# Three-layer relational graph convolution with edge weights, residuals and layer normalisation

A Trainium2 kernel in raw Bass, and a series of changes to it. Each change is traced through the code, then its result is given.

Each of three layers walks 782 tiles of up to 128 edges in 391 pairs: gpsimd gathers source rows into `xg`, the tensor engine forms edge weights in PSUM, vector multiplies them in and scalar applies the ReLU. `collect` then multiplies each tile by its selector matrix into a `pA` bank, and vector adds the result into `acc`; layer 0 also collects the counts that give the mean factors. Node blocks are interleaved with the pairs at the steps in `starts`: a block is transposed, multiplied by the root and relation weights in `mix`, and finished on vector, and in the last layer on scalar too, before sync stores it. Every engine runs its own unrolled step loop, and hand-counted semaphores order engines, PSUM banks and ring slots. A flag computed at the start chooses between this `fast` path and a `general` one.

## The inputs

The reference program's inputs, by name, type and shape:

~~~text
x: float32 [6250, 256]
src: int32 [100000]
dst: int32 [100000]
edge_attr_32: float32 [100000, 32]
edge_type_3: int32 [100000]
L0_gnn_weights: float32 [3, 3, 256, 256]
L0_gnn_roots: float32 [3, 256, 256]
L0_gnn_biases: float32 [3, 256]
L0_gnn_edge_w: float32 [32, 256]
L0_gnn_edge_b: float32 [256]
~~~

## The kernel

This version passes the check below. Parts that the changes do not touch are left out, as marked.

~~~python
import concourse.bass as bass
from concourse import mybir
from contextlib import ExitStack
def head_tile(g):
    return 4 * g + 2 if g < 195 else 0
def quad(j):
    return (j - 2) // 4 if j >= 2 else 195
def plan():
    rest = [g for g in range(195) if not 7 <= g < 22]
    order = [rest[i // 2] if i % 2 == 0 else rest[-1 - i // 2] for i in range(len(rest))]
    order += list(range(7, 22)) + [195]
    place = [4 * order.index(quad(j)) + j - head_tile(quad(j)) for j in range(782)]
    def tile(node, way):
        u = min(1.0, max(0.0, node / 6250.0)) ** 0.5
        return min(782.0, max(0.0, 781.25 * u + way * 6 * (100000 * u * (1 - u)) ** 0.5 / 128))
    spans = [(int(tile(128 * k - 32, -1)) if k else 0, min(782, int(tile(128 * (k + 1), 1)) + 1)) for k in range(49)]
    ready = sorted((max(place[a:b]) // 2 + 3, k) for k, (a, b) in enumerate(spans))
    starts, last = [], -4
    for i, (q, k) in enumerate(ready):
        q = max(q, last + 6)
        q += q % 2 if q < 390 else 0
        starts.append(q)
# ... lines 23 to 45 left out
def gnn_program(nc, x_in, src, dst, edge_attr, edge_type, weights, roots, biases, edge_w, edge_b,
                src_t, dst_t, typ_t, head, head7, head4, due, out):
    F32, F32R, BF16, I32 = mybir.dt.float32, mybir.dt.float32r, mybir.dt.bfloat16, mybir.dt.int32
    ALU = mybir.AluOpType
    ACT = mybir.ActivationFunctionType
    AX = mybir.AxisListType
    DVE = mybir.EngineType.DVE
    N, E, D, R, L = 6250, 100000, 256, 3, 3
    NT = 782
    LAST = E - 128 * (NT - 1)
    NP = NT // 2
    CH = 7
    CL = NT - 128 * (CH - 1)
    WN = 32
    WK = WN * R
    ACC = N * R + WK
    NB = 49
    NLAST = N - 128 * (NB - 1)
    NG = NQ = 196
    XR, SR, TR, AR = 12, 8, 3, 6
    XB, XT, TB = 4, 2, 4
    PAD = 1000000
    BR = 196
    HW = 12
    HIGH = -4096
    x1 = nc.dram_tensor("x1", (N, D), F32).ap()
    x2 = nc.dram_tensor("x2", (N, D), F32).ap()
    attr_t = nc.dram_tensor("attr_t", (NG, 64, 512), F32).ap()
    HR = 128 * R * NB
    sums = nc.dram_tensor("sums", (HR + 128, D), F32).ap()
    xs = [x_in, x1, x2, out]
    order, _, _, blocks, starts, first = plan()
    def rows(k):
        return 128 if blocks[k] < NB - 1 else NLAST
    def tiles_of(g):
        return 4 if g < NG - 1 else NT - 4 * (NG - 1)
    def ring(l, i, depth, per):
        n = l * per + i
        return n % depth, n // depth + 1
    ctx = ExitStack()
    with ctx:
        def sb(name, shape, dt=F32):
            return ctx.enter_context(nc.sbuf_tensor(name, shape, dt))
        def sem(name):
            return ctx.enter_context(nc.semaphore(name))
        def sems(name, n):
            return [sem(f"{name}{i}") for i in range(n)]
# ... lines 93 to 99 left out
        S = sb("S", [128, SR, WK])
        at = sb("at", [128, TR, 512], F32R)
        hs = sb("hs", [128, 3, 4, 64])
        W = sb("W", [128, 8, D])
# ... lines 104 to 136 left out
        HZ = (128 * R * NB + 128) // 2 * D // 128
# ... lines 138 to 141 left out
        for i, k in enumerate(later):
            clear_step[max(1 + i, 2 * reach[k] - 12)] = k
        assert early == [0, 1, 2, 3] + list(range(early[4], NB)) and len(clear_step) == len(later)
        assert all(P0 >= 384 * 4 and P0 + 4 * NT + 2 * D <= 384 * early[4] for k in early)
        assert [clear_step[q] for q in sorted(clear_step)] == later
        assert all(q < 2 * reach[k] for q, k in clear_step.items())
        def cleared(q):
            return 2 + sum(2 * reach[k] <= q for k in later)
        def columns(k):
            return 384 * k, 384 * k + 384 if k < NB - 1 else ACC
        bank = [ctx.enter_context(nc.psum_tensor(f"bank{i}", [128, 512], F32)) for i in range(8)]
        pE = bank[0:2]
        pA = bank[2:4]
        pT = bank[4]
        pH = bank[5]
        steps_of = bank[5][:, 0:148]
        pD = bank[6:8]
        s_cst, s_id, s_zc, s_one, s_ez = (sem(n) for n in ("s_cst", "s_id", "s_zc", "s_one", "s_ez"))
        s_src, s_dst, s_typ, s_ew, s_due = (sem(n) for n in ("s_src", "s_dst", "s_typ", "s_eww", "s_due"))
        s_hd, s_br = sem("s_hd"), sem("s_br")
        s_pf, s_pt, s_pc, s_wsb = (sem(n) for n in ("s_pf", "s_pt", "s_pc", "s_wsb"))
        s_ch = sem("s_ch")
        s_z0 = sem("s_z0")
        s_flag = sem("s_flag")
        s_g = sems("s_g", XR)
        s_e, s_m, s_r, s_S, s_sc, s_acc = (sem(n) for n in ("s_e", "s_m", "s_r", "s_S", "s_sc", "s_acc"))
        s_an = sems("s_an", 3)
        s_hi, s_lo, s_tr, s_atc = sem("s_hi"), sem("s_lo"), sem("s_tr"), sem("s_atc")
        s_ao = sems("s_ao", TR)
        s_at = sems("s_at", TR)
        s_oh, s_ob, s_cn, s_cm, s_inv, s_df = (sem(n) for n in (
            "s_oh", "s_ob", "s_cn", "s_cm", "s_inv", "s_df"))
        s_w = sem("s_w")
        s_xl = sems("s_xl", XB)
        s_x0 = sems("s_x0", 2)
        s_xt, s_xc, s_d0, s_d1, s_f0, s_f1, s_nm, s_z = (sem(n) for n in (
            "s_xt", "s_xc", "s_d0", "s_d1", "s_f0", "s_f1", "s_nm", "s_z"))
        s_rd, s_ax = sem("s_rd"), sem("s_ax")
        s_dc = sems("s_dc", TB)
        s_st, s_sq, s_no = sem("s_st"), sem("s_sq"), sem("s_no")
        s_dm, s_d2, s_hz = sem("s_dm"), sem("s_d2"), sem("s_hz")
        s_xo = sems("s_xo", TB)
        producers = {"load": ("sync", 16), "swdge0": ("gpsimd", 16), "swdge1": ("gpsimd", 16),
                     "swdge2": ("gpsimd", 16), "pool": ("gpsimd", 1), "act": ("scalar", 1),
# ... lines 186 to 188 left out
        block = ctx.enter_context(nc.Block())
        def uses(l, i, depth, per):
            return len(range(i, l * per, depth))
        def tile(n):
            return head_tile(order[n // 4]) + n % 4
        short = order.index(quad(NT - 1))
        def attrs(g):
            return 16 * (g // 3 + 1) + (16 if g % 3 == short % 3 and g >= short else 0)
        def starting(q, lag):
            return [k for k in range(NB) if starts[k] + lag == q]
        def wide(l, k):
            return l == 0 and k < NB - 4 and starts[k + 1] - starts[k] >= 6
        def turn_step(k):
            return starts[k] - (2 if k < NB - 1 else 7)
        def mix_step(l, k, m):
            if m == 0 and k == NB - 1:
                return NP - 2
            return starts[k] + (2 * m if wide(l, k) else 1 + m)
        def products(k, m):
            b = pD[m // 2] if k < NB - 1 else (pT, pT, pE[0], pE[1])[m]
            return b[0:rows(k), 256 * (m % 2):256 * (m % 2) + 256]
        def acc_by(k):
            return min(NT, 2 * (starts[k] - 2))
        def slot(l, j):
            return 4 * ((l * NQ + j // 4) % (SR // 4)) + j % 4
        end = starts[-1] + 16
        G_x, G_sum = xg[:, 0, :], xg[:, 3, :]
        G_w, G_at = xg[0:33, 1, :], xg[0:33, 2, 0:128]
# ... lines 217 to 223 left out
        G_T = t[:, 0:4, :].rearrange("p a (b c) -> p (a b) c", c=128)
        G_t, G_x0, G_xb = xT[:, 0, :], xT[:, 1, :], xblk[:, 0, :]
        G_pk, G_pc = bank[0][:, 256:384], pH[:, 0:147]
        def start_steps():
            return [
# ... lines 229 to 249 left out
        def col(a, i):
            return a[:, i:i + 1] if isinstance(i, int) else a[:, bass.ds(i, 1)]
# ... lines 252 to 298 left out
        def count_steps():
            return [
                ("dve", lambda e, i: e.tensor_scalar(inv[:, :], inv[:, :], 1.0, None, ALU.max)),
                ("dve", lambda e, i: e.reciprocal(inv[:, :], inv[:, :])),
            ]
        def turn_all(e, n):
            for h in range(2):
                e.transpose(bank[0][:, 128 * h:128 * h + n], G_xb[0:n, 128 * h:128 * h + 128], ident[0:n, 0:n])
            for m in range(2, 8):
                ins = e.transpose(bank[m // 4][:, 128 * (m % 4):128 * (m % 4) + 128],
                                  G_h[:, m // 2 - 1, 128 * (m % 2):128 * (m % 2) + 128], ident[:, :])
            return ins
        def mix_all(e, n):
            for m in range(4):
                for h in range(2):
                    ins = e.matmul(pD[m // 2][0:n, 256 * (m % 2):256 * (m % 2) + 256], G_T[:, 2 * m + h, 0:n],
                                   W[:, 2 * ((m - 1) % 4) + h, :], start=(h == 0), stop=(h == 1))
            return ins
# ... lines 317 to 351 left out
        def general(eng, name):
            done = dict.fromkeys(producers, 0)
            last = [None]
            def phase(steps, i0=0, times=1):
# ... lines 356 to 367 left out
                if producers[steps[0][0]][0] == name and last[0]:
                    eng.wait_ge(s_gen[last[0]], done[last[0]])
                if mine and times == 1:
                    issue(i0, 0)
# ... lines 372 to 377 left out
            if name == "sync":
                eng.wait_ge(s_z0, 2)
                eng.wait_ge(s_pc, 3)
                eng.wait_ge(s_atc, 1)
                for i in range(XR):
                    eng.wait_ge(s_g[i], 16)
# ... lines 384 to 394 left out
                phase(node_steps(l, 128), 0, NB - 1)
                phase(node_steps(l, NLAST), NB - 1)
            if name == "sync":
                eng.wait_ge(s_gen["load"], done["load"])
                for l in range(L):
                    eng.wait_ge(s_gen[f"swdge{l}"], done[f"swdge{l}"])
                for i in range(TB):
                    eng.sem_inc(s_xo[i], 16 * uses(L, i, TB, NB))
        def both(eng, name, fast):
            eng.wait_ge(s_flag, 2)
            late = eng.value_load(flag[0:1, 0:1], min_val=0, max_val=128 * 128 * CH + 128 * CH)
            with eng.If(late == 0):
                fast()
            with eng.Else():
                general(eng, name)
        @block.sync
        def _(eng):
# ... lines 412 to 423 left out
            def load_attr(g):
                if g >= 3:
                    eng.wait_ge(s_tr, g - 2)
                a, n = 128 * head_tile(order[g]), tiles_of(g) - (g == short)
                if g == short:
                    eng.wait_ge(s_hz, 1)
                    eng.dma_start(hs[0:LAST, g % 3, 3, 32:64], edge_attr[128 * (NT - 1):E, :]).then_inc(s_an[g % 3], 16)
                eng.dma_start(hs[:, g % 3, 0:n, 32:64], edge_attr[a:a + 128 * n, :]
                              .rearrange("(j p) d -> p j d", p=128)).then_inc(s_an[g % 3], 16)
            def keep_attr(g):
                w = 128 * tiles_of(g)
                eng.wait_ge(s_atc, g + 1)
                eng.dma_start(attr_t[g, :, 0:w], at[0:64, g % TR, 0:w].bitcast(F32)).then_inc(s_ao[g % TR], 16)
            def reload_attr(l, g):
                G = l * NG + g
                eng.wait_ge(s_e, l * NP + 2 * max(0, g - TR + 1))
                w = 128 * tiles_of(g)
                eng.dma_start(at[0:64, G % TR, 0:w].bitcast(F32), attr_t[g, :, 0:w]).then_inc(s_at[G % TR], 16)
            def load_x(l, k):
                K, n = NB * l + k, rows(k)
                if K >= XB:
                    eng.wait_ge(s_rd, K - XB + 1)
                eng.dma_start(xblk[0:n, K % XB, :], xs[l][128 * blocks[k]:128 * blocks[k] + n, :]).then_inc(s_xl[K % XB], 16)
            def load_x0(k):
                n = rows(k)
                if k >= 2:
                    eng.wait_ge(s_ax, k - 1)
                eng.dma_start(x0b[0:n, k % 2, :], x_in[128 * blocks[k]:128 * blocks[k] + n, :]).then_inc(s_x0[k % 2], 16)
            def store(l, k):
                K, n = NB * l + k, rows(k)
                if l < L - 1:
                    eng.wait_ge(s_rd, K + 1)
                else:
                    eng.wait_ge(s_no, k + 1)
                eng.dma_start(xs[l + 1][128 * blocks[k]:128 * blocks[k] + n, :], t[0:n, K % TB, :]).then_inc(s_xo[K % TB], 16)
            for g in range(3):
                load_attr(g)
            def fast():
                for l in range(L):
                    late = (13, 9, 15)[l]
                    for q in range(-4, end):
                        if l == 0 and q % 2 == 0:
                            if 3 <= q // 2 + 4 < NG:
                                load_attr(q // 2 + 4)
                            if 0 <= q // 2 < NG:
                                keep_attr(q // 2)
                        if l and q % 2 == 0 and q // 2 + 2 < NG:
                            reload_attr(l, q // 2 + 2)
                        if q == 0:
                            for i in range(TB if l else 0):
                                eng.wait_ge(s_xo[i], 16 * uses(l, i, TB, NB))
                            if l == 0:
                                load_weights(l)
                            for k in range(XB):
                                load_x(l, k)
                            if l == L - 1:
                                load_x0(0)
                                load_x0(1)
                        if q == 8 and l:
                            load_weights(l)
                        for k in starting(q, 8 if l else 12):
                            if k + XB < NB:
                                load_x(l, k + XB)
                        for k in starting(q, 9):
                            if l == L - 1 and k + 2 < NB:
                                load_x0(k + 2)
                        for k in starting(q, late):
                            store(l, k)
                    if l == 0:
                        for i in range(TR):
                            eng.wait_ge(s_ao[i], 16 * uses(1, i, TR, NG))
            both(eng, "sync", fast)
            for i in range(TB):
                eng.wait_ge(s_xo[i], 16 * uses(L, i, TB, NB))
        @block.gpsimd
        def _(eng):
            eng.memset(p_ew, 0.0).then_inc(s_ez, 1)
            eng.memset(zcol[:, :], 0.0).then_inc(s_zc, 1)
            eng.memset(hs[:, short % 3, 3, 32:64], 0.0).then_inc(s_hz, 1)
            eng.memset(ident[:, :], 0.0).then_inc(s_id, 1)
            eng.wait_ge(s_id, 1)
            eng.affine_select(out=ident[:, :], in_=ident[:, :], compare_op=ALU.not_equal, fill=1.0,
                              base=0, pattern=[[-1, 128]], channel_multiplier=1).then_inc(s_id, 1)
            eng.iota(iota[:, :], [[1, 148]], base=-1, channel_multiplier=0,
                     allow_small_or_imprecise_dtypes=True).then_inc(s_cst, 1)
            eng.memset(ones[:, :], 1.0).then_inc(s_cst, 1)
            eng.memset(mask[:, :], HIGH).then_inc(s_cst, 1)
            eng.memset(eps[:, :], 1e-5).then_inc(s_cst, 1)
            eng.memset(diff[:, :], 0.0).then_inc(s_df, 1)
            for i, (fill, b) in enumerate(((0.5, 0), (-0.5, 1), (0.5, -127))):
                eng.wait_ge(s_df, i + 1)
                eng.affine_select(out=diff[:, :], in_=diff[:, :], compare_op=ALU.not_equal, fill=fill,
                                  base=b, pattern=[[-1, 128]], channel_multiplier=1).then_inc(s_df, 1)
            def gather(l, j):
                n = l * NT + j
                if n >= XR:
                    eng.wait_ge(s_sc, 2 * ((n - XR) // 2 + 1))
                eng.indirect_dma_start(
                    out=xg[:, n % XR, :], out_offset=None, in_=xs[l],
                    in_offset=bass.IndirectOffsetOnAxis(ap=idx[:, tile(j):tile(j) + 1], axis=0)).then_inc(s_g[n % XR], 16)
            eng.wait_ge(s_src, 16)
            for j in range(XR):
                gather(0, j)
            def fast():
                for l in range(L):
                    if l:
                        for i in range(TB):
                            eng.wait_ge(s_xo[i], 16 * uses(l, i, TB, NB))
                    for j in range(0 if l else XR, NT):
                        gather(l, j)
            both(eng, "gpsimd", fast)
        @block.scalar
        def _(eng):
# ... lines 537 to 543 left out
            def clear(a, b):
                eng.activation(acc[:, :, a:b], zcol[:, 0:1].unsqueeze(2).to_broadcast([128, 2, b - a]),
                               ACT.Copy).then_inc(s_z0, 1)
            def high(g):
                eng.wait_ge(s_an[g % 3], attrs(g))
                eng.activation(hs[:, g % 3, :, 0:32].bitcast(F32R), hs[:, g % 3, :, 32:64], ACT.Copy).then_inc(s_hi, 1)
            def attr_copy(g):
                w = 128 * tiles_of(g)
                eng.wait_ge(s_tr, g + 1)
                if g >= TR:
                    eng.wait_ge(s_e, 2 * (g - TR + 1))
                    eng.wait_ge(s_ao[g % TR], 16 * (g // TR))
                eng.activation(at[0:64, g % TR, 0:w], pT[0:64, 0:w], ACT.Copy).then_inc(s_atc, 1)
            eng.wait_ge(s_zc, 1)
            clear(0, 384 * 4)
# ... lines 559 to 561 left out
            def root(k):
                par, n = k % 2, rows(k)
                eng.wait_ge(s_st, k + 1)
                eng.activation(sd[0:n, par, :], mv[0:n, par, 1:2], ACT.Sqrt, bias=eps[0:n, :]).then_inc(s_sq, 1)
            def norm(k):
                K, par, n = NB * (L - 1) + k, k % 2, rows(k)
                eng.wait_ge(s_nm, k + 1)
                eng.activation(t[0:n, K % TB, :], t[0:n, K % TB, :], ACT.Identity, scale=rs[0:n, par, :],
                               bias=nm[0:n, par, :]).then_inc(s_no, 1)
            def fast():
                for l in range(L):
                    for q in range(-6, end):
                        Q = l * NP + q
                        if 0 <= q < NP:
                            eng.wait_ge(s_m, Q + 1)
                            v = xg[:, (2 * Q) % XR:(2 * Q) % XR + 2, :]
                            eng.activation(v, v, ACT.Relu).then_inc(s_r, 1)
                        if l == 0 and q % 2 == 0 and 1 <= (q + 2) // 2 < NG:
                            attr_copy((q + 2) // 2)
                        for k in [k for k in range(NB) if q == turn_step(k) + 1]:
                            K, n = NB * l + k, rows(k)
                            eng.wait_ge(s_xt, K + 1)
                            if K >= XT:
                                eng.wait_ge(s_d0, K - XT + 1)
                            eng.activation(xT[:, K % XT, :].rearrange("p (h n) -> p h n", h=2)[:, :, 0:n],
                                           pT[:, 0:256].rearrange("p (h n) -> p h n", h=2)[:, :, 0:n],
                                           ACT.Copy).then_inc(s_xc, 1)
                        if l == 0 and q % 2 == 0 and 1 <= (q + 6) // 2 < NG:
                            high((q + 6) // 2)
                        if l == 0 and 0 <= q + 1 < NP:
                            for j in (2 * q + 2, 2 * q + 3):
                                if j == 0:
                                    eng.wait_ge(s_pc, 2)
                                if j >= AR:
                                    eng.wait_ge(s_sc, j - AR + 1)
                                eng.activation(oh_a[:, j % AR, :], iota[:, 1:129], ACT.Sign,
                                               bias=lo[:, tile(j):tile(j) + 1]).then_inc(s_oh, 1)
                        if l == 0 and q in clear_step:
                            clear(*columns(clear_step[q]))
                        if l < L - 1:
                            for k in starting(q, 5 if l else 7):
                                eng.wait_ge(s_d1, NB * l + k + 1)
                                a, b = columns(blocks[k])
                                eng.activation(acc[:, :, a:b], zcol[:, 0:1].unsqueeze(2)
                                               .to_broadcast([128, 2, b - a]), ACT.Copy).then_inc(s_z, 1)
                        else:
                            for k in starting(q, 11):
                                root(k)
                            for k in starting(q, 14):
                                norm(k)
            both(eng, "scalar", fast)
        @block.tensor
        def _(eng):
            eng.wait_ge(s_id, 2)
            eng.wait_ge(s_pf, 1)
            eng.wait_ge(s_cst, 2)
            eng.matmul(bank[1][0:1, 510:511], bad[:, 0:1], ones[:, :], start=True, stop=False)
            eng.matmul(bank[1][0:1, 510:511], bad[:, 1:2], ones[:, :], start=False, stop=True).then_inc(s_pt, 1)
            turned = [0]
            def attr_turn(g):
                eng.wait_ge(s_lo, g + 1)
                eng.wait_ge(s_atc, g)
                eng.wait_ge(s_xc, turned[0])
                for i in range(tiles_of(g)):
                    last = eng.transpose(pT[0:64, 128 * i:128 * i + 128], hs[:, g % 3, i, :], ident[:, :])
                last.then_inc(s_tr, 1)
            attr_turn(0)
            eng.wait_ge(s_wsb, 2)
            eng.wait_ge(s_one, 1)
            def edge_weights(l, q):
                Q = l * NP + q
                g = q // 2
                sl, times = ring(l, g, TR, NG)
                if q % 2 == 0:
                    if l == 0:
                        eng.wait_ge(s_atc, g + 1)
                    else:
                        eng.wait_ge(s_at[sl], 16 * (times - uses(1, sl, TR, NG)))
                if Q >= 2:
                    eng.wait_ge(s_m, Q - 1)
                if l and q == 0:
                    eng.wait_ge(s_f0, NB * l)
                    eng.wait_ge(s_f1, NB * l)
                for i in range(2):
                    c = 256 * (q % 2) + 128 * i
                    for p in range(2):
                        last = eng.matmul(pE[Q % 2][:, 256 * i:256 * i + 256], at[:, sl, c:c + 128],
                                          wsb[:, p, :], start=(p == 0), stop=(p == 1))
                last.then_inc(s_e, 1)
            def collect(l, q):
                V = l * NP + q
                eng.wait_ge(s_r, V + 1)
                if V >= 2:
                    eng.wait_ge(s_acc, 2 * (V - 1))
                eng.wait_ge(s_S, q // 2 + 1 + l * NQ)
                if l == 0:
                    eng.wait_ge(s_ob, q // 2 + 1)
                    eng.wait_ge(s_oh, 2 * V + 2)
                    for i in range(2):
                        eng.matmul(pA[V % 2][:, 384:384 + HW], oh_a[:, (2 * V + i) % AR, :],
                                   oh_b[:, slot(l, 2 * q + i), :], start=(i == 0), stop=(i == 1))
                for i in range(2):
                    n = 2 * V + i
                    for h in range(2):
                        last = eng.matmul(pA[V % 2][:, 192 * i + 96 * h:192 * i + 96 * h + 96],
                                          xg[:, n % XR, 128 * h:128 * h + 128], S[:, slot(l, 2 * q + i), :],
                                          start=True, stop=True)
                    last.then_inc(s_sc, 1)
            def count(k):
                V = starts[k]
                eng.wait_ge(s_acc, min(NT - 2, 2 * (V - 1)))
                if k == 0:
                    eng.wait_ge(s_df, 4)
                else:
                    eng.wait_ge(s_inv, 2 * k - 1)
                eng.wait_ge(s_cn, min(NP, starts[k] - 1))
                eng.matmul(pA[V % 2][:, 400:403], diff[:, :], cnt[:, 3 * blocks[k]:3 * blocks[k] + 3],
                           start=True, stop=True).then_inc(s_cm, 1)
            def turn_x(l, k):
                K, n = NB * l + k, rows(k)
                eng.wait_ge(s_xl[K % XB], 16 * (K // XB + 1))
                if K:
                    eng.wait_ge(s_xc, K)
                if l == 0:
                    eng.wait_ge(s_atc, min(NG, turn_step(k) // 2 + 2))
                    turned[0] += 1
                for h in range(2):
                    last = eng.transpose(pT[:, 128 * h:128 * h + n], xblk[0:n, K % XB, 128 * h:128 * h + 128],
                                         ident[0:n, 0:n])
                last.then_inc(s_xt, 1)
            def mix(l, k, m):
                K, n = NB * l + k, rows(k)
                o = products(k, m)
                if k == NB - 1 and m == 0:
                    eng.wait_ge(s_atc, NG)
                if k == NB - 1 and m == 2:
                    eng.wait_ge(s_m, (l + 1) * NP)
                if m == 0:
                    eng.wait_ge(s_xc, K + 1)
                if m == 0 and 0 < k < NB - 1:
                    eng.wait_ge(s_f0, K)
                if m == 0:
                    if k == 0:
                        eng.wait_ge(s_w, 80 * (l + 1))
                if m == 1:
                    eng.wait_ge(s_acc, l * NT + acc_by(k))
                if m == 2 and 0 < k < NB - 1:
                    eng.wait_ge(s_f1, K)
                for h in range(2):
                    r = m - 1
                    a = (acc[:, h, 384 * blocks[k] + r:384 * blocks[k] + r + 3 * (n - 1) + 1:3] if m
                         else xT[:, K % XT, 128 * h:128 * h + n])
                    last = eng.matmul(o, a, W[:, 2 * (r % 4) + h, :], start=(h == 0), stop=(h == 1))
                if m % 2:
                    last.then_inc(pair_done[m // 2], 1)
                elif k == NB - 1:
                    last.then_inc(s_d2 if m else s_dm, 1)
            pair_done = [s_d0, s_d1]
            def fast():
                for l in range(L):
                    for q in range(-3, end):
                        if 0 <= q + 1 < NP:
                            edge_weights(l, q + 1)
                        if l == 0:
                            for k in starting(q, 1):
                                count(k)
                        if 0 <= q - 1 < NP:
                            collect(l, q - 1)
                        for k in range(NB):
                            for m in range(R + 1):
                                if q == mix_step(l, k, m):
                                    mix(l, k, m)
                        if l == 0 and q % 2 and 1 <= (q + 3) // 2 < NG:
                            attr_turn((q + 3) // 2)
                        for k in range(NB):
                            if q == turn_step(k):
                                turn_x(l, k)
            both(eng, "tensor", fast)
        @block.vector
        def _(eng):
            chain = [0]
            def link(ins):
                chain[0] += 1
                ins.then_inc(s_ch, 1)
                eng.wait_ge(s_ch, chain[0])
            def split(g):
                raw, high = hs[:, g % 3, :, 32:64], hs[:, g % 3, :, 0:32]
                eng.wait_ge(s_hi, g + 1)
                eng.tensor_tensor(raw, raw, high, ALU.subtract).then_inc(s_lo, 1)
            eng.memset(at[64:128, :, :].bitcast(F32), 1.0).then_inc(s_one, 1)
            link(eng.memset(cnt[:, :], 0.0))
            eng.wait_ge(s_dst, 16)
# ... lines 754 to 775 left out
            eng.wait_ge(s_pt, 1)
            eng.tensor_copy(flag[:, :], bank[1][0:1, 510:511]).then_inc(s_flag, 1)
            link(eng.tensor_scalar(lo[:, :].bitcast(I32), p_dst, 127, None, ALU.bitwise_and))
            eng.tensor_scalar(lo[:, :], lo[:, :].bitcast(I32), -1.0, 0.5, ALU.mult, ALU.add).then_inc(s_pc, 1)
# ... lines 780 to 783 left out
            eng.wait_ge(s_wsb, 2)
            def selectors(l, q):
                j, w = 2 * q, min(4, NT - 2 * q)
                c = tile(j)
                at4 = slot(l, j)
                if l or j >= SR:
                    eng.wait_ge(s_sc, l * NT + (j - 4 if j >= SR else 0 if j else -2))
                eng.tensor_tensor(S[:, at4:at4 + w, :], steps_of[:, 1:WK + 1].unsqueeze(1).to_broadcast([128, w, WK]),
                                  kr[:, c:c + w].unsqueeze(2).to_broadcast([128, w, WK]),
                                  ALU.is_equal).then_inc(s_S, 1)
                if l == 0:
                    f = 3 * first[quad(c)]
                    eng.tensor_tensor(oh_b[:, at4:at4 + w, :],
                                      steps_of[:, 1 + f:1 + f + HW].unsqueeze(1).to_broadcast([128, w, HW]),
                                      hb[:, c:c + w].unsqueeze(2).to_broadcast([128, w, HW]),
                                      ALU.is_equal).then_inc(s_ob, 1)
            def add_sums(l, q, i):
                V = l * NP + q
                n = 2 * V + i
                if l == 0 and i == 0 and (q == 0 or cleared(q) > cleared(q - 1)):
                    eng.wait_ge(s_z0, cleared(q))
                eng.wait_ge(s_sc, 2 * V + 2)
                if n:
                    eng.wait_ge(s_acc, n)
                a = acc[:, :, bass.ds(bases.pop(2 * q + i), WK)]
                eng.tensor_tensor(a, a, pA[V % 2][:, 192 * i:192 * i + 192]
                                  .rearrange("p (h w) -> p h w", h=2), ALU.add).then_inc(s_acc, 1)
            def block_ops(l, k):
                K, n = NB * l + k, rows(k)
                i = K % TB
                tt = t[0:n, i, :]
                def wait_own():
                    eng.wait_ge(s_dc[i], steps[i])
                def op(ins):
                    steps[i] += 1
                    ins.then_inc(s_dc[i], 1)
                def mean(r):
                    m = r + 1
                    return eng.scalar_tensor_tensor(tt, products(k, m),
                                                    inv[0:n, 3 * blocks[k] + r:3 * blocks[k] + r + 1],
                                                    tt, ALU.mult, ALU.add)
                def first():
                    if k < NB - 1:
                        eng.wait_ge(s_d0, K + 1)
                    else:
                        eng.wait_ge(s_dm, l + 1)
                    eng.wait_ge(s_xo[i], 16 * (K // TB))
                    op(eng.tensor_tensor(tt, products(k, 0), bias[0:n, :], ALU.add))
                def mean0():
                    wait_own()
                    if k == NB - 1:
                        eng.wait_ge(s_d0, K + 1)
                    eng.wait_ge(s_inv, 2 * min(K + 1, NB))
                    mean(0).then_inc(s_f0, 1)
                def mean1():
                    eng.wait_ge(s_f0, K + 1)
                    if k < NB - 1:
                        eng.wait_ge(s_d1, K + 1)
                    else:
                        eng.wait_ge(s_d2, l + 1)
                    op(mean(1))
                def mean2():
                    wait_own()
                    if k == NB - 1:
                        eng.wait_ge(s_d1, K + 1)
                    mean(2).then_inc(s_f1, 1)
                def residual():
                    eng.wait_ge(s_f1, K + 1)
                    if l == L - 1 and k == NB - 1:
                        eng.wait_ge(s_ax, k + 1)
                    eng.scalar_tensor_tensor(tt, tt, 0.0, xblk[0:n, K % XB, :], ALU.max, ALU.add).then_inc(s_rd, 1)
                def add_x():
                    eng.wait_ge(s_rd, K + 1)
                    eng.wait_ge(s_x0[k % 2], 16 * (k // 2 + 1))
                    eng.tensor_tensor(tt, tt, x0b[0:n, k % 2, :], ALU.add).then_inc(s_ax, 1)
                def join():
                    eng.wait_ge(s_xc, K + 1)
                    eng.wait_ge(s_x0[k % 2], 16 * (k // 2 + 1))
                    v = xblk[0:n, K % XB, :]
                    eng.tensor_tensor(v, v, x0b[0:n, k % 2, :], ALU.add).then_inc(s_ax, 1)
                def stats():
                    if k < NB - 1:
                        eng.wait_ge(s_ax, k + 1)
                    else:
                        eng.wait_ge(s_rd, K + 1)
                    op(eng.bn_stats(bst[0:n, k % 2, :], tt))
                def aggr():
                    wait_own()
                    if k >= 2:
                        eng.wait_ge(s_sq, k - 1)
                    eng.bn_aggr(mv[0:n, k % 2, :], bst[0:n, k % 2, :]).then_inc(s_st, 1)
                def pause():
                    pass
                def recip():
                    eng.wait_ge(s_sq, k + 1)
                    if k >= 2:
                        eng.wait_ge(s_no, k - 1)
                    op(eng.reciprocal(rs[0:n, k % 2, :], sd[0:n, k % 2, :]))
                def shift():
                    wait_own()
                    eng.wait_ge(s_st, k + 1)
                    eng.scalar_tensor_tensor(nm[0:n, k % 2, :], mv[0:n, k % 2, 0:1], -1.0, rs[0:n, k % 2, :],
                                             ALU.mult, ALU.mult).then_inc(s_nm, 1)
                ops = [first, mean0, mean1, mean2, residual]
                if k == NB - 1 and l < L - 1:
                    return [first], [mean0, mean1, mean2, residual]
                if k == NB - 1:
                    return [join, first], [mean0, mean1, mean2, residual, stats, aggr, recip, shift]
                if wide(l, k):
                    return [o for f in ops for o in (f, pause)]
                return ops if l < L - 1 else ops + [add_x, stats, aggr, pause, recip, shift]
            def add_counts(q):
                f = 3 * first[quad(tile(2 * q))]
                if q == NP - 1:
                    eng.wait_ge(s_sc, NT)
                eng.wait_ge(s_cn, q)
                eng.wait_ge(s_cm, sum(p - 1 <= q for p in starts))
                eng.tensor_tensor(cnt[:, f:f + HW], cnt[:, f:f + HW], pA[q % 2][:, 384:384 + HW],
                                  ALU.add).then_inc(s_cn, 1)
            def count_ops(k, i):
                v = inv[:, 3 * blocks[k]:3 * blocks[k] + 3]
                if i == 0:
                    eng.wait_ge(s_cm, k + 1)
                    eng.tensor_scalar(v, pA[starts[k] % 2][:, 400:403], 1.0, None, ALU.max).then_inc(s_inv, 1)
                else:
                    eng.wait_ge(s_inv, 2 * k + 1)
                    eng.reciprocal(v, v).then_inc(s_inv, 1)
            steps = [0] * TB
            bases = {}
            def fast():
                for l in range(L):
                    todo = {}
                    for q in range(-6, end):
                        Q = l * NP + q
                        if 0 <= q < NP and q % 2 == 0:
                            w, c = min(4, NT - 2 * q), tile(2 * q)
                            row, c = 32 * ((c + 2) // BR), (c + 2) % BR
                            _, vals = nc.values_load_multi_w_load_instructions(
                                brow[row:row + 1, c:c + w], engines=[DVE], min_val=0, max_val=R * (N - 1),
                                skip_runtime_bounds_check_because="three times a node's number")
                            bases.update({2 * q + i: v for i, v in enumerate(vals)})
                        if 0 <= q < NP:
                            for i in range(2):
                                n = 2 * Q + i
                                eng.wait_ge(s_g[n % XR], 16 * (n // XR + 1))
                            eng.wait_ge(s_e, Q + 1)
                            v = xg[:, (2 * Q) % XR:(2 * Q) % XR + 2, :]
                            eng.tensor_tensor(v, v, pE[Q % 2][:, :].rearrange("p (i d) -> p i d", i=2),
                                              ALU.mult).then_inc(s_m, 1)
                        if q == 2 and l:
                            eng.wait_ge(s_z, NB * l)
                        if q == NP:
                            assert not todo
                            early_ops, final_ops = block_ops(l, NB - 1)
                            for f in early_ops:
                                f()
                        if q == NP + 1 and l == 0:
                            add_counts(q - 2)
                        if 0 <= q - 2 < NP:
                            add_sums(l, q - 2, 0)
                        if 0 <= q < NP and q % 2 == 0:
                            selectors(l, q)
                        if l == 0 and q % 2 and 1 <= (q + 6) // 2 < NG:
                            split((q + 6) // 2)
                        for k in list(todo):
                            todo[k].pop(0)()
                            if not todo[k]:
                                del todo[k]
                        for k in range(NB):
                            if q == starts[k] + 2 and k < NB - 1:
                                todo[k] = block_ops(l, k)
                        if l == 0:
                            for i, lag in ((0, 2), (1, 3)):
                                for k in starting(q, lag):
                                    if k < NB - 1:
                                        count_ops(k, i)
                            if 0 <= q - 2 < NP - 1:
                                add_counts(q - 2)
                        if 0 <= q - 2 < NP:
                            add_sums(l, q - 2, 1)
                        if q == NP + 1:
                            if l == 0:
                                count_ops(NB - 1, 0)
                                count_ops(NB - 1, 1)
                            for f in final_ops:
                                f()
            both(eng, "vector", fast)
_INS = ["x", "src", "dst", "edge_attr_32", "edge_type_3", "L0_gnn_weights", "L0_gnn_roots", "L0_gnn_biases",
        "L0_gnn_edge_w", "L0_gnn_edge_b"]
def kernel(**inputs):
    import numpy as _np
    import concourse.bacc as _bacc
# ... lines 976 to 979 left out
    for name in _INS:
        a = _np.ascontiguousarray(inputs[name])
        arrays[f"in_{name}_dram"] = a
        args.append(nc.dram_tensor(f"in_{name}_dram", a.shape, _mybir.dt.from_np(a.dtype), kind="ExternalInput").ap())
    def given(name, a):
        a = _np.ascontiguousarray(a)
        arrays[f"in_{name}_dram"] = a
        args.append(nc.dram_tensor(f"in_{name}_dram", a.shape, _mybir.dt.from_np(a.dtype), kind="ExternalInput").ap())
    def turned(a, pad):
        a = _np.ascontiguousarray(a)
        full = _np.full((128 * 782,), pad, a.dtype)
        full[0:a.size] = a
        return full.reshape(782, 128).T
# ... lines 993 to 1001 left out
    out = nc.dram_tensor("out_0_dram", (6250, 256), _mybir.dt.float32, kind="ExternalOutput").ap()
# ... lines 1003 to 1006 left out
~~~

## The check

Each version is built for the chip and then run in the instruction-level simulator with its race detector on. The run must end, and the outputs must be finite and agree with the reference within bounds. A version can fail by a data race (a PSUM bank conflict among them), a semaphore race, a deadlock, NaN or inf, wrong values, a read of memory that it has not written, or a refusal by the build. The simulator fills memory that was never written with NaN and refuses most reads of bytes that still belong to an earlier tile.

## Change 1, to the kernel above

~~~diff
--- before.py
+++ after.py
@@ -199,7 +199,7 @@
         def wide(l, k):
             return l == 0 and k < NB - 4 and starts[k + 1] - starts[k] >= 6
         def turn_step(k):
-            return starts[k] - (2 if k < NB - 1 else 7)
+            return starts[k] - (2 if k < NB - 1 else 8)
         def mix_step(l, k, m):
             if m == 0 and k == NB - 1:
                 return NP - 2
@@ -398,8 +398,6 @@
                 eng.wait_ge(s_gen["load"], done["load"])
                 for l in range(L):
                     eng.wait_ge(s_gen[f"swdge{l}"], done[f"swdge{l}"])
-                for i in range(TB):
-                    eng.sem_inc(s_xo[i], 16 * uses(L, i, TB, NB))
         def both(eng, name, fast):
             eng.wait_ge(s_flag, 2)
             late = eng.value_load(flag[0:1, 0:1], min_val=0, max_val=128 * 128 * CH + 128 * CH)
@@ -492,9 +490,9 @@
                     if l == 0:
                         for i in range(TR):
                             eng.wait_ge(s_ao[i], 16 * uses(1, i, TR, NG))
+                for i in range(TB):
+                    eng.wait_ge(s_xo[i], 16 * uses(L, i, TB, NB))
             both(eng, "sync", fast)
-            for i in range(TB):
-                eng.wait_ge(s_xo[i], 16 * uses(L, i, TB, NB))
         @block.gpsimd
         def _(eng):
             eng.memset(p_ew, 0.0).then_inc(s_ez, 1)
~~~

The last block's `turn_step` moves from seven to eight steps before its start, and the closing `s_xo` waits move into the sync engine's `fast`, while `general` drops its `s_xo` increments. Two things are to be checked: whether the `s_atc` wait in `turn_x` covers the copy of every `attr_turn` issued into `pT` before it, and whether each path still ends only after its output stores land.

Tile 1 is placed last, at 781, so the last start is 781 // 2 + 3 = 393 and `turn_step(48)` becomes 385, the only odd turn step. At tensor step 385 of layer 0 the loop issues `attr_turn((q + 3) // 2)`, which is `attr_turn(194)`, and right after it `turn_x(0, 48)`. The copy that empties `pT` for group 194 raises `s_atc` to 195. `turn_x` waits for `turn_step(k) // 2 + 2` = 192 + 2 = 194, which covers the groups through 193 and not 194. Its `s_xc` wait for 48 names block 47's copy, which scalar issues well before `attr_copy(194)` at its step 386.

So the block transposes write `pT[:, 0:256]` while `attr_copy(194)` may still be reading `pT[0:64, 0:w]`: the same bank and overlapping columns.

For the stores, the dropped `sem_inc` calls were sync's own, made after its `s_gen` waits. In `fast` the waits follow the last `store`, at step 408 of `end` = 409. That place holds; the unordered write to `pT` remains.

Verdict: it fails with a data race.

Result: the version failed with a data race.

~~~text
PsumBankConflict: PSUM bank conflict (core 0): Activation READ(bank4) and the earlier PE WRITE(bank4) both use PSUM bank 4, partitions 0-31, and nothing orders them: the earlier instruction is PE instruction #5170 and engine Activation is only synchronized with PE instructions through #5168. Two engines may not access one 2048-byte PSUM bank within the same 32-partition quadrant at the same time, reads included and whether or not their bytes overlap (here partitions 0-127 on PE and 0-63 on Activation): the bank is one single-ported RAM per partition and the hardware does not arbitrate. On trn2 the NEFF runs to completion and NRT reports TRAINIUM_NC_ERROR_TYPE_PSUM_COLLISION (NRT_EXEC_COMPLETED_WITH_ERR, code 1004), a colliding read can return corrupted data and a colliding Activation or DVE write is mostly dropped; measured for every pairing of a PE write, an Activation read or write and a DVE read or write in one block, clean across quadrants and across banks. Order the two with a semaphore wait, or put them on different banks. (neuron-cc's scheduler fences such pairs, in a pass concourse does not run; Tile serializes the accesses to each PSUM bank.)
[cut]
~~~

## Change 2, to the kernel above

~~~diff
--- before.py
+++ after.py
@@ -202,11 +202,14 @@
             return starts[k] - (2 if k < NB - 1 else 7)
         def mix_step(l, k, m):
             if m == 0 and k == NB - 1:
-                return NP - 2
+                return NP - 1
             return starts[k] + (2 * m if wide(l, k) else 1 + m)
         def products(k, m):
             b = pD[m // 2] if k < NB - 1 else (pT, pT, pE[0], pE[1])[m]
             return b[0:rows(k), 256 * (m % 2):256 * (m % 2) + 256]
+        def sums_bank(l, q, i):
+            V = l * NP + q
+            return pA[(V + (i if q == NP - 1 else 0)) % 2]
         def acc_by(k):
             return min(NT, 2 * (starts[k] - 2))
         def slot(l, j):
@@ -651,7 +654,9 @@
             def collect(l, q):
                 V = l * NP + q
                 eng.wait_ge(s_r, V + 1)
-                if V >= 2:
+                if l and q == 0:
+                    eng.wait_ge(s_acc, 2 * V)
+                elif V >= 2:
                     eng.wait_ge(s_acc, 2 * (V - 1))
                 eng.wait_ge(s_S, q // 2 + 1 + l * NQ)
                 if l == 0:
@@ -662,14 +667,16 @@
                                    oh_b[:, slot(l, 2 * q + i), :], start=(i == 0), stop=(i == 1))
                 for i in range(2):
                     n = 2 * V + i
+                    if q == NP - 1 and i == 1:
+                        eng.wait_ge(s_acc, 2 * V)
                     for h in range(2):
-                        last = eng.matmul(pA[V % 2][:, 192 * i + 96 * h:192 * i + 96 * h + 96],
+                        last = eng.matmul(sums_bank(l, q, i)[:, 192 * i + 96 * h:192 * i + 96 * h + 96],
                                           xg[:, n % XR, 128 * h:128 * h + 128], S[:, slot(l, 2 * q + i), :],
                                           start=True, stop=True)
                     last.then_inc(s_sc, 1)
             def count(k):
                 V = starts[k]
-                eng.wait_ge(s_acc, min(NT - 2, 2 * (V - 1)))
+                eng.wait_ge(s_acc, 2 * (V - 1) if k < NB - 1 else NT)
                 if k == 0:
                     eng.wait_ge(s_df, 4)
                 else:
@@ -802,11 +809,11 @@
                 n = 2 * V + i
                 if l == 0 and i == 0 and (q == 0 or cleared(q) > cleared(q - 1)):
                     eng.wait_ge(s_z0, cleared(q))
-                eng.wait_ge(s_sc, 2 * V + 2)
+                eng.wait_ge(s_sc, 2 * V + (1 + i if q == NP - 1 else 2))
                 if n:
                     eng.wait_ge(s_acc, n)
                 a = acc[:, :, bass.ds(bases.pop(2 * q + i), WK)]
-                eng.tensor_tensor(a, a, pA[V % 2][:, 192 * i:192 * i + 192]
+                eng.tensor_tensor(a, a, sums_bank(l, q, i)[:, 192 * i:192 * i + 192]
                                   .rearrange("p (h w) -> p h w", h=2), ALU.add).then_inc(s_acc, 1)
             def block_ops(l, k):
                 K, n = NB * l + k, rows(k)
@@ -922,6 +929,12 @@
                                 brow[row:row + 1, c:c + w], engines=[DVE], min_val=0, max_val=R * (N - 1),
                                 skip_runtime_bounds_check_because="three times a node's number")
                             bases.update({2 * q + i: v for i, v in enumerate(vals)})
+                        if q == NP - 1:
+                            selectors(l, q)
+                            add_sums(l, q - 2, 0)
+                            if l == 0:
+                                add_counts(q - 2)
+                            add_sums(l, q - 2, 1)
                         if 0 <= q < NP:
                             for i in range(2):
                                 n = 2 * Q + i
@@ -932,13 +945,25 @@
                                               ALU.mult).then_inc(s_m, 1)
                         if q == 2 and l:
                             eng.wait_ge(s_z, NB * l)
-                        if q == NP:
+                        if q == NP - 1:
                             assert not todo
                             early_ops, final_ops = block_ops(l, NB - 1)
+                            add_sums(l, q - 1, 0)
+                            if l == 0:
+                                add_counts(q - 1)
+                            add_sums(l, q - 1, 1)
                             for f in early_ops:
                                 f()
-                        if q == NP + 1 and l == 0:
-                            add_counts(q - 2)
+                            if l == 0:
+                                add_counts(q)
+                            add_sums(l, q, 0)
+                            add_sums(l, q, 1)
+                            if l == 0:
+                                count_ops(NB - 1, 0)
+                                count_ops(NB - 1, 1)
+                            for f in final_ops:
+                                f()
+                            break
                         if 0 <= q - 2 < NP:
                             add_sums(l, q - 2, 0)
                         if 0 <= q < NP and q % 2 == 0:
@@ -961,12 +986,6 @@
                                 add_counts(q - 2)
                         if 0 <= q - 2 < NP:
                             add_sums(l, q - 2, 1)
-                        if q == NP + 1:
-                            if l == 0:
-                                count_ops(NB - 1, 0)
-                                count_ops(NB - 1, 1)
-                            for f in final_ops:
-                                f()
             both(eng, "vector", fast)
 _INS = ["x", "src", "dst", "edge_attr_32", "edge_type_3", "L0_gnn_weights", "L0_gnn_roots", "L0_gnn_biases",
         "L0_gnn_edge_w", "L0_gnn_edge_b"]
~~~

Each layer's last vector steps are reordered and end with a `break`, and the final pair's sums are split over both `pA` banks through `sums_bank`. Two things are to be checked: whether the `s_acc` waits in `collect` and `count` hold each `pA` write until vector reads of that bank finish, and whether every wait in the reordered tail is met by work other engines can still issue.

For the final pair, `sums_bank` puts tile 780 in `pA[V % 2]` and tile 781 in the other bank. Tile 780's bank last held pair V - 2, covered by `s_acc` at 2 * (V - 1). Tile 781's bank held pair V - 1; the added wait for `2 * V` covers its sums, and `add_counts(q - 1)` sits before the second of them on the in-order vector queue. The next layer's pair 0 reuses that bank and also waits for `2 * V`. The last `count`, at start 393, writes `pA[1]`, where layer 0 put tile 781, and waits for all 782 sums.

Vector step 390 issues sums 388, multiply 390, sums 389, `first`, counts 390, sums 390. Sums 389 need `collect` 389, whose threshold 776 is already met. `first` needs `mix(l, 48, 0)`, queued before `collect` 390. That `collect` needs 778 and 780, both supplied ahead of the `s_sc` wait for 782. Counts run for 0 to 387 in the loop, then 388, 389 and 390: 391 increments, so the last `count` proceeds.

Verdict: it passes the check.

Result: the version passed the check.

## Change 3, to the kernel above

~~~diff
--- before.py
+++ after.py
@@ -156,6 +156,7 @@
         pH = bank[5]
         steps_of = bank[5][:, 0:148]
         pD = bank[6:8]
+        pX = pD[0][:, 0:256]
         s_cst, s_id, s_zc, s_one, s_ez = (sem(n) for n in ("s_cst", "s_id", "s_zc", "s_one", "s_ez"))
         s_src, s_dst, s_typ, s_ew, s_due = (sem(n) for n in ("s_src", "s_dst", "s_typ", "s_eww", "s_due"))
         s_hd, s_br = sem("s_hd"), sem("s_br")
@@ -205,8 +206,10 @@
                 return NP - 2
             return starts[k] + (2 * m if wide(l, k) else 1 + m)
         def products(k, m):
-            b = pD[m // 2] if k < NB - 1 else (pT, pT, pE[0], pE[1])[m]
+            b = pD[m // 2] if k < NB - 1 else (pD[0], pD[1], pE[0], pE[1])[m]
             return b[0:rows(k), 256 * (m % 2):256 * (m % 2) + 256]
+        def weights_bank(l, q):
+            return (pE[0], pE[1], pT)[q % 3] if l else pE[q % 2]
         def acc_by(k):
             return min(NT, 2 * (starts[k] - 2))
         def slot(l, j):
@@ -461,14 +464,14 @@
             def fast():
                 for l in range(L):
                     late = (13, 9, 15)[l]
-                    for q in range(-4, end):
-                        if l == 0 and q % 2 == 0:
+                    for q in range(-6, end):
+                        if l == 0 and q % 2 == 0 and q >= -4:
                             if 3 <= q // 2 + 4 < NG:
                                 load_attr(q // 2 + 4)
                             if 0 <= q // 2 < NG:
                                 keep_attr(q // 2)
-                        if l and q % 2 == 0 and q // 2 + 2 < NG:
-                            reload_attr(l, q // 2 + 2)
+                        if l and q % 2 == 0 and q // 2 + 3 < NG:
+                            reload_attr(l, q // 2 + 3)
                         if q == 0:
                             for i in range(TB if l else 0):
                                 eng.wait_ge(s_xo[i], 16 * uses(l, i, TB, NB))
@@ -584,7 +587,7 @@
                             if K >= XT:
                                 eng.wait_ge(s_d0, K - XT + 1)
                             eng.activation(xT[:, K % XT, :].rearrange("p (h n) -> p h n", h=2)[:, :, 0:n],
-                                           pT[:, 0:256].rearrange("p (h n) -> p h n", h=2)[:, :, 0:n],
+                                           pX.rearrange("p (h n) -> p h n", h=2)[:, :, 0:n],
                                            ACT.Copy).then_inc(s_xc, 1)
                         if l == 0 and q % 2 == 0 and 1 <= (q + 6) // 2 < NG:
                             high((q + 6) // 2)
@@ -617,11 +620,9 @@
             eng.wait_ge(s_cst, 2)
             eng.matmul(bank[1][0:1, 510:511], bad[:, 0:1], ones[:, :], start=True, stop=False)
             eng.matmul(bank[1][0:1, 510:511], bad[:, 1:2], ones[:, :], start=False, stop=True).then_inc(s_pt, 1)
-            turned = [0]
             def attr_turn(g):
                 eng.wait_ge(s_lo, g + 1)
                 eng.wait_ge(s_atc, g)
-                eng.wait_ge(s_xc, turned[0])
                 for i in range(tiles_of(g)):
                     last = eng.transpose(pT[0:64, 128 * i:128 * i + 128], hs[:, g % 3, i, :], ident[:, :])
                 last.then_inc(s_tr, 1)
@@ -637,15 +638,17 @@
                         eng.wait_ge(s_atc, g + 1)
                     else:
                         eng.wait_ge(s_at[sl], 16 * (times - uses(1, sl, TR, NG)))
-                if Q >= 2:
-                    eng.wait_ge(s_m, Q - 1)
+                if l:
+                    eng.wait_ge(s_m, max(l * NP, Q - 2))
+                elif q >= 2:
+                    eng.wait_ge(s_m, q - 1)
                 if l and q == 0:
                     eng.wait_ge(s_f0, NB * l)
                     eng.wait_ge(s_f1, NB * l)
                 for i in range(2):
                     c = 256 * (q % 2) + 128 * i
                     for p in range(2):
-                        last = eng.matmul(pE[Q % 2][:, 256 * i:256 * i + 256], at[:, sl, c:c + 128],
+                        last = eng.matmul(weights_bank(l, q)[:, 256 * i:256 * i + 256], at[:, sl, c:c + 128],
                                           wsb[:, p, :], start=(p == 0), stop=(p == 1))
                 last.then_inc(s_e, 1)
             def collect(l, q):
@@ -682,24 +685,22 @@
                 eng.wait_ge(s_xl[K % XB], 16 * (K // XB + 1))
                 if K:
                     eng.wait_ge(s_xc, K)
-                if l == 0:
-                    eng.wait_ge(s_atc, min(NG, turn_step(k) // 2 + 2))
-                    turned[0] += 1
+                    eng.wait_ge(s_f0, K)
                 for h in range(2):
-                    last = eng.transpose(pT[:, 128 * h:128 * h + n], xblk[0:n, K % XB, 128 * h:128 * h + 128],
+                    last = eng.transpose(pX[:, 128 * h:128 * h + n], xblk[0:n, K % XB, 128 * h:128 * h + 128],
                                          ident[0:n, 0:n])
                 last.then_inc(s_xt, 1)
             def mix(l, k, m):
                 K, n = NB * l + k, rows(k)
                 o = products(k, m)
-                if k == NB - 1 and m == 0:
+                if k == NB - 1 and m == 1 and l == 0:
                     eng.wait_ge(s_atc, NG)
+                if k == NB - 1 and m == 1 and l:
+                    eng.wait_ge(s_m, (l + 1) * NP - 1)
                 if k == NB - 1 and m == 2:
                     eng.wait_ge(s_m, (l + 1) * NP)
                 if m == 0:
                     eng.wait_ge(s_xc, K + 1)
-                if m == 0 and 0 < k < NB - 1:
-                    eng.wait_ge(s_f0, K)
                 if m == 0:
                     if k == 0:
                         eng.wait_ge(s_w, 80 * (l + 1))
@@ -719,9 +720,10 @@
             pair_done = [s_d0, s_d1]
             def fast():
                 for l in range(L):
+                    ahead = 2 if l else 1
                     for q in range(-3, end):
-                        if 0 <= q + 1 < NP:
-                            edge_weights(l, q + 1)
+                        if 0 <= q + ahead < NP:
+                            edge_weights(l, q + ahead)
                         if l == 0:
                             for k in starting(q, 1):
                                 count(k)
@@ -928,7 +930,7 @@
                                 eng.wait_ge(s_g[n % XR], 16 * (n // XR + 1))
                             eng.wait_ge(s_e, Q + 1)
                             v = xg[:, (2 * Q) % XR:(2 * Q) % XR + 2, :]
-                            eng.tensor_tensor(v, v, pE[Q % 2][:, :].rearrange("p (i d) -> p i d", i=2),
+                            eng.tensor_tensor(v, v, weights_bank(l, q)[:, :].rearrange("p (i d) -> p i d", i=2),
                                               ALU.mult).then_inc(s_m, 1)
                         if q == 2 and l:
                             eng.wait_ge(s_z, NB * l)
~~~

Block transposes move from `pT` to `pX` in `pD[0]`, later layers rotate edge weights over three banks one step further ahead, and the last block's products move. Two things are to be checked: whether `turn_x` and `mix` write `pD` only after the previous block's products there are read, and whether the `s_m`, `s_e` and `s_at` waits fit the three-bank rotation and earlier `reload_attr`.

`turn_x` waits for `s_f0` at K. `mean0` of block K - 1 raises it, after `first` on the same vector queue, so both reads of `pD[0]` are over. `mix` m = 0 comes later on the tensor queue and waits for `s_xc` at K + 1, when scalar has emptied `pX`. For `pD[1]`, m = 2 keeps its `s_f1` wait for blocks 1 to 47, and `edge_weights(l, 0)` waits for both semaphores at `NB * l` before block 0. The last block's m = 1 waits for all 782 sums, which vector issues after block 47's operations (`assert not todo`).

Pair q reuses the bank of pair q - 3. `s_m` at Q - 2 means multiplies through Q - 3 are done, and the first three pairs wait for `l * NP`. `pT` is free by then, because layer 0's pair 390 waited for `s_atc` at 196. Group g reloads the slot of g - 3 once `s_e` reaches `l * NP` + 2(g - 2), that is through pair 2g - 5. Sync issues it at step 2g - 6; tensor issues pair 2g - 5 at 2g - 7 and pair 2g at 2g - 2.

Verdict: it passes the check.

Result: the version passed the check.

## Change 4, on top of change 2

~~~diff
--- before.py
+++ after.py
@@ -932,8 +932,6 @@
                         if q == NP - 1:
                             selectors(l, q)
                             add_sums(l, q - 2, 0)
-                            if l == 0:
-                                add_counts(q - 2)
                             add_sums(l, q - 2, 1)
                         if 0 <= q < NP:
                             for i in range(2):
~~~

The `add_counts(q - 2)` call between the two `add_sums(l, q - 2, ...)` calls at step `NP - 1` is removed. Two things are to be checked: whether `add_counts` still runs once for every step, so that the later `s_cn` waits can be met, and whether the counts in `pA` are read before `collect` writes that bank again.

`add_counts(q)` waits for `s_cn` to reach q and adds one. In layer 0 the loop body calls it for pairs 0 to 387, up to step 389, which leaves `s_cn` at 388. At step 390 the call for pair 388 is gone, so the next one is `add_counts(389)`, which waits for 389. The calls that could raise `s_cn` further are this one and one behind it on the vector queue, and vector stops there.

Before stopping, `add_sums(0, 389, 0)` has brought `s_acc` to 779. Tensor's `collect(0, 390)` passes its first `s_acc` wait, 778, and then parks before tile 781 on `s_acc` at 780. Behind it stand the last `count` and `mix(0, 48, 1)` onward, so `s_d1` and `s_rd` never reach 49, and scalar's clear and sync's store of the last block park too.

The counts of pair 388 in `pA[0]` are a second fault. `collect(0, 390)` needs only 778 before it overwrites columns 384 to 395, so they are lost. The halt comes before the last block's mean factors are formed: a deadlock.

Verdict: it deadlocks.

Result: the version deadlocked.

~~~text
DeadlockException: Deadlock detected!
simulate(): machine quiescent with 25 timeline(s) still parked — deadlock:
  core 0 I-1047: parked on SemWait { wait: SyncWait { sync_type: semaphore, id: 171, ant_name: Some("s_rd"), wait_mode: sem_ge_imm, wait_value: Some(49), wait_reg: None }, receive_overhead_ns: 0 }
  core 0 I-16170: parked on SemWait { wait: SyncWait { sync_type: semaphore, id: 166, ant_name: Some("s_d1"), wait_mode: sem_ge_imm, wait_value: Some(49), wait_reg: None }, receive_overhead_ns: 8 }
  core 0 I-16172: parked on DeviceAcquire { device: Engine { engine: Activation, component: WAIT_STAGE }, role: OTHER, parts: DeviceParts { mask: 65535, mode: 0 } }
  core 0 I-16174: parked on DeviceAcquire { device: Engine { engine: Activation, component: WAIT_STAGE }, role: OTHER, parts: DeviceParts { mask: 65535, mode: 0 } }
[cut]
~~~

## Change 5, on top of change 3

~~~diff
--- before.py
+++ after.py
@@ -155,8 +155,8 @@
         pT = bank[4]
         pH = bank[5]
         steps_of = bank[5][:, 0:148]
+        pX = bank[5][:, 256:512]
         pD = bank[6:8]
-        pX = pD[0][:, 0:256]
         s_cst, s_id, s_zc, s_one, s_ez = (sem(n) for n in ("s_cst", "s_id", "s_zc", "s_one", "s_ez"))
         s_src, s_dst, s_typ, s_ew, s_due = (sem(n) for n in ("s_src", "s_dst", "s_typ", "s_eww", "s_due"))
         s_hd, s_br = sem("s_hd"), sem("s_br")
@@ -685,6 +685,7 @@
                 eng.wait_ge(s_xl[K % XB], 16 * (K // XB + 1))
                 if K:
                     eng.wait_ge(s_xc, K)
+                if l and k == 0:
                     eng.wait_ge(s_f0, K)
                 for h in range(2):
                     last = eng.transpose(pX[:, 128 * h:128 * h + n], xblk[0:n, K % XB, 128 * h:128 * h + 128],
@@ -701,6 +702,8 @@
                     eng.wait_ge(s_m, (l + 1) * NP)
                 if m == 0:
                     eng.wait_ge(s_xc, K + 1)
+                if m == 0 and 0 < k < NB - 1:
+                    eng.wait_ge(s_f0, K)
                 if m == 0:
                     if k == 0:
                         eng.wait_ge(s_w, 80 * (l + 1))
~~~

`pX` moves from `pD[0]` to columns 256 to 511 of `bank[5]`, and the per-block `s_f0` wait moves from `turn_x` to `mix`. Two things are to be checked: whether tensor writes and scalar reads of `pX` may share `bank[5]` with the vector reads of `steps_of` in `selectors`, and whether every `mix` into `pD[0]`, the last block's included, follows the previous block's reads.

`steps_of` is `bank[5][:, 0:148]`, and `selectors` reads it on vector at every even step. `pX` is now columns 256 to 511 of the same bank, written by `turn_x` and read by scalar. The Trainium skill's page on PSUM bars two engines from one bank and quadrant at once, even on disjoint columns, so a semaphore has to separate them.

The first block ends at place 23, so `starts[0]` = 23 // 2 + 3 = 14 and its `turn_x` is issued at tensor step 12. It waits only for `s_xl`; tensor work ahead of it needs multiplies through pair 11 and selectors through step 10. At vector step 12 `selectors(0, 12)` follows `add_sums(0, 10, 0)`, whose `s_sc` wait for 22 reaches `collect(0, 10)` at tensor step 11. Neither side waits for the other, so the transposes can overlap the read of `steps_of`.

The `pD[0]` order does hold: blocks 1 to 47 wait in `mix`, block 0 in `turn_x`. Before the last block, the `s_m` wait in `edge_weights(l, 390)` follows block 47's reads on the vector queue. Bank 5 is the collision.

Verdict: it fails with a data race.

Result: the version failed with a data race.

~~~text
PsumBankConflict: PSUM bank conflict (core 0): DVE READ(bank5) and the earlier PE WRITE(bank5) both use PSUM bank 5, partitions 0-31, and nothing orders them: the earlier instruction is PE instruction #164 and engine DVE is only synchronized with PE instructions through #148. Two engines may not access one 2048-byte PSUM bank within the same 32-partition quadrant at the same time, reads included and whether or not their bytes overlap (here partitions 0-127 on PE and 0-127 on DVE): the bank is one single-ported RAM per partition and the hardware does not arbitrate. On trn2 the NEFF runs to completion and NRT reports TRAINIUM_NC_ERROR_TYPE_PSUM_COLLISION (NRT_EXEC_COMPLETED_WITH_ERR, code 1004), a colliding read can return corrupted data and a colliding Activation or DVE write is mostly dropped; measured for every pairing of a PE write, an Activation read or write and a DVE read or write in one block, clean across quadrants and across banks. Order the two with a semaphore wait, or put them on different banks. (neuron-cc's scheduler fences such pairs, in a pass concourse does not run; Tile serializes the accesses to each PSUM bank.)
[cut]
~~~
